# A change to a kernel

A Trainium2 kernel in raw Bass. Each change is traced through the code before it is run; then its result is given, and at the end why.

## The inputs

From the reference program:

~~~python
kernel_name = 'mk_adj_preln_d4_adj_r2_f394b6'
~~~

The reference program's inputs, by name, type and shape:

~~~text
x: float32 [32, 256, 128]
adj: int32 [32, 256, 256]
L0_gnn_W_msg: float32 [128, 128]
L0_gnn_W_upd: float32 [128, 128]
L0_gnn_bias: float32 [128]
L1_gnn_W: float32 [128, 128]
L1_gnn_b: float32 [128]
L1_gnn_a: float32 [64, 1]
L2_gnn_W1: float32 [64, 128]
L2_gnn_b1: float32 [64]
L2_gnn_g1: float32 [64]
L2_gnn_be1: float32 [64]
L2_gnn_W2: float32 [1, 64]
L2_gnn_b2: float32 [1]
L2_gnn_Wg: float32 [128, 128]
L2_gnn_bg: float32 [128]
L2_gnn_gg: float32 [128]
L2_gnn_beg: float32 [128]
L2_gnn_Wt: float32 [128, 256]
L2_gnn_bt: float32 [128]
~~~

## The kernel

This version passes the check below. Parts that the changes do not touch are left out, as marked.

~~~python
from contextlib import ExitStack
import concourse.bass as bass
from concourse import mybir
F32 = mybir.dt.float32
BF16 = mybir.dt.bfloat16
I32 = mybir.dt.int32
ALU = mybir.AluOpType
ACT = mybir.ActivationFunctionType
AX_X = mybir.AxisListType.X
P = 128
B = 32
N = 256
F = 128
T = N // P
HEADS = 4
HD = F // HEADS
MID = 64
HALF = N // 2
GROUPS = 4
ROWS = P // GROUPS
SPAN = ROWS // 2
STEPS = SPAN
CHUNK = GROUPS * T * HALF
WRAP = N + HALF
NEG = -9.0e15
EPS = 1e-5
LEAK = 0.01
SCORE_SCALE = float(F) ** -0.5
RING = 8
LANES = 3
POOL_AT = (0, 1, 3, 4, 6, 8, 9, 11, 12, 14)
DVE_AT = (2, 5, 7, 10, 13, 15)
MADE_AT = (3, 8, 13)
KEPT_AT = (0, 1, 2, 4, 5, 6, 7, 9, 10, 11, 12, 14, 15)
KEPT = len(KEPT_AT)
MADE = len(MADE_AT)
STORE_SLOT = (0, 1, 2, 3, 0, 1, 2, 3, 0, 1, 2, 3, 2)
STORE_SLOTS = 4
COPY_ON_DVE = (1, 6, 11)
STATS_LAG = 3
COPY_LAG = 3
RECT_SLOTS = 6
RECT_ON_DVE = (0, 2, 5, 7, 11)
RECT_ON_ACT = (1, 4, 6, 10, 12, 15)
LEAKY_KEPT = (9, 14)
RECT_AT = tuple(sorted(RECT_ON_DVE + RECT_ON_ACT))
DEPTH = 5
MADE_BEFORE = 2
PAIRS_AHEAD = 8
def wait(eng, sem, count):
    if not isinstance(count, int) or count > 0:
        eng.wait_ge(sem, count)
def sweep(eng, depth, body):
    first = depth + 2 + depth % 2
    for n in range(first):
        body(n, n % 2)
    with eng.Fori(first // 2, B // 2) as pair:
        body(pair * 2, 0)
        body(pair * 2 + 1, 1)
    for n in range(B, B + depth):
        body(n, n % 2)
def turns(eng, depth, body):
    first = 14
    for n in range(first):
        body(n, n % 2, n % 6)
    with eng.Fori(0, (B - first) // 6) as turn:
        for j in range(first, first + 6):
            body(turn * 6 + j, j % 2, j % 6)
    for n in range(B, B + depth):
        body(n, n % 2, n % 6)
def is_kept(k):
    return k in KEPT_AT
def kept_index(k):
    return KEPT_AT.index(k)
def same_slot(m):
    return [i for i in range(KEPT) if STORE_SLOT[i] == STORE_SLOT[m]]
def stores_before(b, m):
    alike = same_slot(m)
    return b * len(alike) + alike.index(m)
def triples(eng, body):
    for b in range(2):
        body(b, b)
    with eng.Fori(0, (B - 2) // 3) as t:
        for j in range(3):
            body(t * 3 + (2 + j), (2 + j) % 3)
def upto(n):
    return min(n, B) if isinstance(n, int) else n
def has(b):
    return not isinstance(b, int) or 0 <= b < B
def build(nc, x, adj, w_msg, w_upd, bias0, w_l1, b_l1, a_l1, w1, b1, g1, be1, w2, b2, wg, bg, gg, beg, wt, bt, out):
    skew = nc.dram_tensor("skew", (T, P, N), F32, kind="Internal")
    kept = nc.dram_tensor("kept", (B * KEPT, P, CHUNK), F32, kind="Internal")
    resid = nc.dram_tensor("resid", (P, B * N), F32, kind="Internal")
    masks = nc.dram_tensor("masks", (P, B * T * N), BF16, kind="Internal")
    with ExitStack() as ctx:
        def sb(name, shape, dt=F32):
            return ctx.enter_context(nc.sbuf_tensor(name, shape, dt))
        def sem(name):
            return ctx.enter_context(nc.semaphore(name))
        XR = sb("XR", [P, B * N])
        MN = sb("MN", [P, B * T * N], BF16)
        HT3 = sb("HT3", [P, B * WRAP])
        YG = sb("YG", [P, B * N])
        H = sb("H", [P, 2, T, F])
        HT = sb("HT", [P, 2, N])
        ARENA = sb("ARENA", [P, 12 * CHUNK])
        def unit(i):
            return ARENA[:, i * CHUNK:(i + 1) * CHUNK]
        PD = [ARENA[:, 2 * i * CHUNK:2 * (i + 1) * CHUNK] for i in range(6)] + [
            YG[:, 2 * i * CHUNK:2 * (i + 1) * CHUNK] for i in range(2)]
        OUTGOING = [YG[:, (4 + i) * CHUNK:(5 + i) * CHUNK] for i in range(STORE_SLOTS)]
        SPARE = MN[:, :].bitcast(F32)
        AFTER = [YG[:, i * CHUNK:(i + 1) * CHUNK] for i in range(8)]
        MD = [ARENA[:, 2 * i * CHUNK:2 * (i + 1) * CHUNK] for i in range(2)] + [YG[:, 0:2 * CHUNK]]
        MADE_OUT = [unit(4), unit(5), AFTER[2]]
        K = [unit(6 + i) for i in range(6)] + [SPARE[:, i * CHUNK:(i + 1) * CHUNK] for i in range(7)]
        RECT = [SPARE[:, 7 * CHUNK:8 * CHUNK]] + AFTER[3:8]
        PR = ARENA[:, 0:4 * CHUNK].rearrange("p (s t n) -> p s t n", s=2, t=T)
        PTA = ARENA[:, 4 * CHUNK:8 * CHUNK].rearrange("p (s t n) -> p s t n", s=2, t=T)
        AJ = unit(8).bitcast(I32).rearrange("p (s n) -> p s n", s=2)
        A01 = unit(9).rearrange("p (s n) -> p s n", s=2)
        ZM = unit(10)[:, 0:2 * T * (F + 1)].rearrange("p (s t f) -> p s t f", s=2, t=T)
        EI = unit(10)[:, 768:768 + 2 * T * HEADS].rearrange("p (s t h) -> p s t h", s=2, t=T)
        ZU = unit(11)[:, 0:2 * T * F].rearrange("p (s n) -> p s n", s=2)
        V = YG[:, 6016:6016 + 2 * T * F].rearrange("p (s t f) -> p s t f", s=2, t=T)
        H1 = YG[:, 3456:3968].rearrange("p (s t f) -> p s t f", s=2, t=T)
        H2 = YG[:, 3968:4480].rearrange("p (s t f) -> p s t f", s=2, t=T)
        HT1 = YG[:, 4480:4992].rearrange("p (s n) -> p s n", s=2)
        HT2 = YG[:, 6544:7056].rearrange("p (s n) -> p s n", s=2)
        XS = YG[:, 4992:5504].rearrange("p (s n) -> p s n", s=2)
        NTS = YG[:, 5504:6016].rearrange("p (s n) -> p s n", s=2)
        XM = YG[:, 512:1024].rearrange("p (s n) -> p s n", s=2)
        BTB = YG[:, 2688:2688 + F]
        WJ = YG[:, 0:HEADS * P].rearrange("p (h i) -> p h i", h=HEADS)
        WV = YG[:, 1024:1024 + F + HEADS]
        WM = YG[:, 2048:2048 + 2 * F].rearrange("p (h d) -> p h d", d=HD)
        W01 = YG[:, 2304:2304 + 2 * F]
        B0 = YG[:, 2560:2560 + F]
        WL1 = WV[:, 0:F]
        BL1 = YG[:, 2816:2816 + F]
        AB = YG[:, 2944:2944 + 2 * HD]
        WGN = YG[:, 3008:3008 + F]
        WTN = YG[:, 3136:3136 + 2 * F]
        SM = sb("SM", [P, 1, T * N])
        PT = sb("PT", [P, 1, T * N])
        BNS = SM[:, 0, 0:STEPS * 12]
        BAG = PT[:, 0, 0:2 * B]
        SQ = PT[:, 0, 2 * B:4 * B]
        SM3 = unit(0).rearrange("p (s n) -> p s n", s=2)
        HR = ARENA[:, 4 * CHUNK:4 * CHUNK + 6 * N].rearrange("p (r t f) -> p r t f", r=6, t=T)
        YL = unit(3)[:, 0:2 * N].rearrange("p (s n) -> p s n", s=2)
        IDB = unit(5)[:, 512:576].bitcast(BF16)
        YT = unit(3)[:, 2 * N:4 * N].rearrange("p (s n) -> p s n", s=2)
        OUT = unit(2)[:, 0:2 * N].rearrange("p (s n) -> p s n", s=2)
        PT3 = unit(1).rearrange("p (s n) -> p s n", s=2)
        SS = HT[:, 0, :]
        STATS = sb("STATS", [P, B * T * 8])
        ST = STATS[:, 0:B * T * 6]
        MS = STATS[:, B * T * 6:B * T * 7]
        VB = STATS[:, B * T * 7:B * T * 8]
        U = STATS[:, :].rearrange("p (t j) -> p t j", t=T)
        VA = HT[:, 0, 0:B * T]
        X0 = SM[:, 0, 0:5 * B * T].rearrange("p (k g) -> p k g", k=5)
        RSTD = sb("RSTD", [P, B * T])
        NBIAS = sb("NBIAS", [P, B * T])
        BY = sb("BY", [P, B * 6])
        MV = sb("MV", [P, 4])
        small = sb("small", [P, 128])
        DEG = small[:, 0:8].rearrange("p (s k t) -> p s k t", s=2, k=2)
        AGL = small[:, 8:24].rearrange("p (l s t k) -> p l s t k", l=2, s=2, t=T)
        CS = small[:, 104:104 + HEADS]
        RDEN = small[:, 108:124].rearrange("p (s g) -> p s g", s=2)
        CONST = small[:, 80:84].rearrange("p (k t) -> p k t", k=2)
        RT = small[:, 84:90].rearrange("p (k t) -> p k t", k=3)
        STL = small[:, 32:80].rearrange("p (l s t k) -> p l s t k", l=2, s=2, t=T)
        mx = sb("mx", [P, 2, 8])
        rs = sb("rs", [P, 2, 8])
        SUMS = rs[:, :, :].rearrange("p a b -> p (a b)")[:, 0:6 * T].rearrange("p (r t) -> p r t", r=6)
        INV = rs[:, 1, 4:8].rearrange("p (s t) -> p s t", s=2)
        ident = sb("ident", [P, P])
        MNB = H[:, 1, :, :].rearrange("p t f -> p (t f)").bitcast(BF16)
        fold = H[:, 0, 0, :]
        ones = sb("ones", [P, P])
        WA = sb("WA", [P, 2 * HEADS])
        CE = sb("CE", [P, 2 * HEADS])
        W1N = YG[0:MID, 7424:7424 + F]
        W1T = sb("W1T", [P, MID])
        PC = sb("PC", [P, 16])
        W2P = sb("W2P", [P, ROWS + SPAN])
        WREL = sb("WREL", [P, ROWS + SPAN])
        WLIN = sb("WLIN", [P, ROWS + SPAN])
        WGT = sb("WGT", [P, F])
        WTT = sb("WTT", [P, 2, F])
        PSUM = ctx.enter_context(nc.psum_tensor("PSUM", [P, 4096], F32))
        PW = [PSUM[:, i * 1024:(i + 1) * 1024] for i in range(4)]
        PS = [PSUM[:, i * 512:(i + 1) * 512] for i in (6, 7)]
        XB = PS[1][:, 0:N]
        AGG = PS[1][:, N:N + 3]
        BANK = [PSUM[:, i * 512:(i + 1) * 512] for i in range(8)]
        ZB = BANK[5]
        VEB = BANK[5][:, 0:T * (F + HEADS)].rearrange("p (t f) -> p t f", t=T)
        AGB = BANK[6].rearrange("p (t f) -> p t f", t=T)
        AVT = BANK[4][:, 0:N]
        SCORE = [PSUM[:, i * 512:i * 512 + N] for i in (4, 5)]
        B1, G1, BE1, W2C, B2C = (PC[:, i:i + 1] for i in range(5))
        BG, GG, BEG = (PC[:, i:i + 1] for i in range(5, 8))
        SCALE1, SHIFT1, C0, SC0 = (PC[:, i:i + 1] for i in range(8, 12))
        SCALEY, SHIFTY = PC[:, 12:13], PC[:, 13:14]
        SHIFTA = PC[:, 14:15]
        def xr(b, t=None):
            return XR[:, bass.ds(b * N, N)] if t is None else XR[:, bass.ds(b * N + t * F, F)]
        def mn(b, t=None):
            return MN[:, bass.ds(b * T * N, T * N)] if t is None else MN[:, bass.ds(b * T * N + t * N, N)]
        X_LOADS = 4
        x_loaded = [sem(f"x_loaded{i}") for i in range(X_LOADS)]
        par_loaded = sem("par_loaded")
        adj_loaded = [sem(f"adj_loaded{i}") for i in range(2)]
        const_made = sem("const_made")
        prep_pe = sem("prep_pe")
        prep_v = sem("prep_v")
        vchain = sem("vchain")
        vstep = sem("vstep")
        pstep = sem("pstep")
        sd_ready = sem("sd_ready")
        sd_root = sem("sd_root")
        pchain = sem("pchain"); h0 = sem("h0"); t0 = sem("t0"); ht0 = sem("ht0"); z0 = sem("z0"); zm0 = sem("zm0"); zu0 = sem("zu0"); a01_ready = sem("a01_ready")
        agg0 = sem("agg0"); deg0 = sem("deg0"); o0 = sem("o0"); xr0 = sem("xr0");
        st1 = sem("st1"); ag1 = sem("ag1"); ln1 = sem("ln1")
        x_var = sem("x_var"); norm_ready = sem("norm_ready"); zub0 = sem("zub0"); xb1 = sem("xb1"); ec1 = sem("ec1"); nt1 = sem("nt1"); xsb2 = sem("xsb2")
        h1 = sem("h1"); t1 = sem("t1"); ht1 = sem("ht1"); ve1 = sem("ve1"); v1 = sem("v1"); ei1 = sem("ei1"); ej1 = sem("ej1")
        zmask = [sem(f"zmask_t{i}") for i in range(T)]; zl = [sem(f"zl_t{i}") for i in range(T)]
        mx1 = [sem(f"mx_t{i}") for i in range(T)]; p1 = [sem(f"p_t{i}") for i in range(T)]
        ptr1 = [sem(f"ptr_{i}") for i in range(2 * T)]; ptc1 = [sem(f"ptc_{i}") for i in range(2 * T)]
        o1 = sem("o1"); r1 = sem("r1"); n1 = sem("n1"); nx1 = sem("nx1"); xr1 = sem("xr1")
        st2 = sem("st2"); ag2 = sem("ag2"); ln2 = sem("ln2")
        h2 = sem("h2"); t2 = sem("t2"); ht2 = sem("ht2"); hw_b = sem("hw_b"); hw2 = sem("hw2"); xs2 = sem("xs2"); hwg2 = sem("hwg2")
        x_saved = [sem(f"x_saved{i}") for i in range(2)]; x_back = sem("x_back"); st3 = sem("st3"); ag3 = sem("ag3"); ln3 = sem("ln3")
        h3 = sem("h3"); t3 = sem("t3"); ht_3 = sem("ht_3")
        ht3 = sem("ht3")
        xb_ready = sem("xb_ready"); mask_made = sem("mask_made"); mask_saved = sem("mask_saved"); mask_in = sem("mask_in"); mask_back = sem("mask_back")
        copied_act = sem("copied_by_act"); copied_dve = sem("copied_by_dve"); stats_agg = sem("stats_agg"); agg_saved = sem("agg_saved")
        diff_pool = sem("diff_pool"); diff_dve = sem("diff_dve"); abs_a = sem("abs_a"); pair_a = sem("pair_a")
        stats_a = sem("stats_a")
        slot_moved = [sem(f"slot_moved{i}") for i in range(KEPT)]
        stored_a, back_b = slot_moved[0:STORE_SLOTS], slot_moved
        consts_b = sem("consts_b")
        diff_b = sem("diff_b"); abs_b = sem("abs_b"); pair_b = sem("pair_b")
        affine_made = sem("affine_made"); leaky_made = sem("leaky_made"); rect_act = sem("rect_act"); rect_dve = sem("rect_dve"); score_b = sem("score_b")
        affine_kept = sem("affine_kept"); leaky_kept = sem("leaky_kept")
        s_out = sem("s_out"); skewed = sem("skewed"); zeroed = sem("zeroed"); u_in = sem("u_in")
        full_b = sem("full_b"); mask_b = sem("mask_b"); own_b = sem("own_b"); max_b = sem("max_b"); exp_b = sem("exp_b"); rec_b = sem("rec_b")
        norm_b = sem("norm_b"); tr_b = sem("tr_b"); trc_b = sem("trc_b");
        yg_b = sem("yg_b"); ygs_b = sem("ygs_b"); by_b = sem("by_b")
        bn_y = sem("bn_y"); yl1 = sem("yl1"); yl2 = sem("yl2"); o2 = sem("o2"); xr2 = sem("xr2")
        g3 = sem("g3"); mx3 = sem("mx3"); e3 = sem("e3"); tr3 = sem("tr3"); pt3 = sem("pt3"); av3 = sem("av3")
        rc3 = sem("rc3"); fin3 = sem("fin3"); stored = [sem(f"stored{i}") for i in range(2)]
        block = ctx.enter_context(nc.Block())
        def ahead(b, k):
            return bass.AP(HT3, b * WRAP + k + 1, [[B * WRAP, P], [P - 1, T], [SPAN, 2 * GROUPS], [1, HALF]])
        def here(b, k):
            return bass.AP(HT3, b * WRAP + k, [[B * WRAP, P], [P, T], [SPAN, 2 * GROUPS], [0, HALF]])
        def here_in_psum(k):
            return bass.AP(PSUM, 7 * 512 + k, [[4096, P], [P, T], [SPAN, 2 * GROUPS], [0, HALF]])
        def pairs(d):
            return d.rearrange("p (m t d) -> p t m d", m=2 * GROUPS, t=T)
        def halves(d):
            return d.rearrange("p (g h c) -> p g h c", g=GROUPS, h=2)
        def lane(phase, k):
            return PW[(phase + k) % LANES]
        def wait_copied(eng, b, k):
            if k in COPY_ON_DVE:
                eng.wait_ge(copied_dve, known(eng, b * len(COPY_ON_DVE) + COPY_ON_DVE.index(k) + 1))
            else:
                by_act = [q for q in KEPT_AT if q not in COPY_ON_DVE]
                eng.wait_ge(copied_act, known(eng, b * len(by_act) + by_act.index(k) + 1))
        def wait_stored(eng, b, m):
            wait(eng, stored_a[STORE_SLOT[m]], stores_before(b, m) * 16)
        def known(eng, value):
            return eng.snap(value) if eng is nc.sync and not isinstance(value, int) else value
        def slot(k):
            return K[kept_index(k)]
        def wait_loaded(eng, b, k):
            m = kept_index(k)
            eng.wait_ge(back_b[m], (b + (1 + B * STORE_SLOT.count(m))) * 16)
        def wait_rect_free(eng, b, k):
            r = RECT_AT.index(k)
            if r >= RECT_SLOTS:
                eng.wait_ge(score_b, b * STEPS + RECT_AT[r - RECT_SLOTS] + 1)
            elif has(b - 1):
                before = max(i for i in range(len(RECT_AT)) if i % RECT_SLOTS == r)
                eng.wait_ge(score_b, (b - 1) * STEPS + RECT_AT[before] + 1)
        def rect_of(k):
            return RECT[RECT_AT.index(k) % RECT_SLOTS]
        params = [
            (W01[:, 0:F], w_msg), (W01[:, F:2 * F], w_upd), (WL1[:, :], w_l1),
            (B0[:, :], bias0.rearrange("(a f) -> a f", a=1).broadcast_to([P, F])),
            (BL1[:, :], b_l1.rearrange("(a f) -> a f", a=1).broadcast_to([P, F])),
            (AB[:, :], a_l1.rearrange("d a -> a d").broadcast_to([P, 2 * HD])),
            (W1N[:, :], w1), (WGN[:, :], wg), (WTN[:, :], wt),
            (BTB[:, :], bt.rearrange("(a f) -> a f", a=1).broadcast_to([P, F])),
            (B2C, b2.rearrange("(a f) -> a f", a=1).broadcast_to([P, 1])),
            (BG, bg.rearrange("(p a) -> p a", a=1)), (GG, gg.rearrange("(p a) -> p a", a=1)),
            (BEG, beg.rearrange("(p a) -> p a", a=1)),
        ]
        for half in range(2):
            rows = slice(half * MID, (half + 1) * MID)
            params += [(PC[rows, 0:1], b1.rearrange("(p a) -> p a", a=1)),
                       (PC[rows, 1:2], g1.rearrange("(p a) -> p a", a=1)),
                       (PC[rows, 2:3], be1.rearrange("(p a) -> p a", a=1)),
                       (PC[rows, 3:4], w2.rearrange("a p -> p a"))]
        @block.sync
        def _(sp):
            def load_x(i):
                per = B // X_LOADS
                src = x[i * per:(i + 1) * per].rearrange("b (t p) f -> p (b t) f", p=P)
                dst = XR[:, i * per * N:(i + 1) * per * N].rearrange("p (g f) -> p g f", f=F)
                sp.dma_start(dst, src).then_inc(x_loaded[i], 16)
            def load_adj(b, s):
                start, used = known(sp, b * (N * N)), known(sp, b - 1)
                wait(sp, a01_ready, used)
                sp.dma_start(AJ[:, s, :].rearrange("p (t j) -> p t j", t=T),
                             bass.AP(adj.tensor, start, [[N, P], [P * N, T], [1, N]])).then_inc(adj_loaded[s], 16)
            def save_resid(b, s):
                sp.wait_ge(xsb2, known(sp, b + 1))
                sp.dma_start(bass.AP(resid, known(sp, b * N), [[B * N, P], [1, N]]), XS[:, s, :]).then_inc(x_saved[s], 16)
            load_x(0)
            load_adj(0, 0)
            load_adj(1, 1)
            for i in range(1, X_LOADS):
                load_x(i)
            def front(n, u):
                if has(n) and not (isinstance(n, int) and n < 2):
                    load_adj(n, u)
                if has(n - 11):
                    save_resid(n - 11, 1 - u)
            sweep(sp, 11, front)
            sp.wait_ge(mask_made, B)
            sp.dma_start(masks[:, :], MN[:, :]).then_inc(mask_saved, 16)
            def keep(b):
                start = known(sp, b * (KEPT * P * CHUNK))
                for m, k in enumerate(KEPT_AT):
                    wait_copied(sp, b, k)
                    sp.dma_start(bass.AP(kept, start + m * P * CHUNK, [[CHUNK, P], [1, CHUNK]]),
                                 OUTGOING[STORE_SLOT[m]]).then_inc(stored_a[STORE_SLOT[m]], 16)
            with sp.Fori(0, B) as b:
                keep(b)
            for i in range(STORE_SLOTS):
                sp.wait_ge(stored_a[i], 16 * B * STORE_SLOT.count(i))
            sp.wait_ge(mask_saved, 16)
            sp.wait_ge(pair_a, 2 * B * STEPS)
            def load_mask(b):
                wait(sp, mask_b, known(sp, b))
                sp.dma_start(MNB, bass.AP(masks, known(sp, b * (T * N)), [[B * T * N, P], [1, T * N]])).then_inc(mask_in, 16)
            def second_pass(b):
                start = known(sp, b * (KEPT * P * CHUNK))
                for m, k in enumerate(KEPT_AT):
                    if has(b - 1):
                        sp.wait_ge(score_b, known(sp, (b - 1) * STEPS + (k + 1)))
                    sp.dma_start(K[m], bass.AP(kept, start + m * P * CHUNK, [[CHUNK, P], [1, CHUNK]])).then_inc(back_b[m], 16)
                if has(b - 1):
                    load_mask(b - 1)
            second_pass(0)
            with sp.Fori(1, B) as b:
                second_pass(b)
            load_mask(B - 1)
            sp.wait_ge(score_b, B * STEPS)
            sp.wait_ge(u_in, 16 * B)
            def rows_and_masks(pair):
                rows, cols = known(sp, pair * (2 * N)), known(sp, pair * (2 * T * N))
                wait(sp, x_back, known(sp, pair * 16))
                sp.dma_start(YG[:, bass.ds(rows, 2 * N)], bass.AP(resid, rows, [[B * N, P], [1, 2 * N]])).then_inc(x_back, 16)
                wait(sp, mask_back, known(sp, pair * 16))
                sp.dma_start(MN[:, bass.ds(cols, 2 * T * N)],
                             bass.AP(masks, cols, [[B * T * N, P], [1, 2 * T * N]])).then_inc(mask_back, 16)
            def store(b, s):
                start, ready = known(sp, b * (N * F)), known(sp, b + 1)
                sp.wait_ge(fin3, ready)
                sp.dma_start(bass.AP(out.tensor, start, [[F, P], [P * F, T], [1, F]]),
                             OUT[:, s, :].rearrange("p (t f) -> p t f", t=T)).then_inc(stored[s], 16)
            for pair in range(PAIRS_AHEAD):
                rows_and_masks(pair)
            with sp.Fori(0, B // 2 - PAIRS_AHEAD) as pair:
                store(pair * 2, 0)
                store(pair * 2 + 1, 1)
                rows_and_masks(pair + PAIRS_AHEAD)
            with sp.Fori(B // 2 - PAIRS_AHEAD, B // 2) as pair:
                store(pair * 2, 0)
                store(pair * 2 + 1, 1)
            for s in range(2):
                sp.wait_ge(stored[s], 16 * (B // 2))
        @block.gpsimd
        def _(pool):
            pool.memset(ident[:, :], 0.0).then_inc(const_made, 1)
            pool.wait_ge(const_made, 1)
            pool.affine_select(out=ident[:, :], in_=ident[:, :], compare_op=ALU.not_equal, fill=1.0,
                               base=0, pattern=[[-1, P]], channel_multiplier=1).then_inc(const_made, 1)
            pool.memset(ones[:, :], 1.0).then_inc(const_made, 1)
            pool.memset(CONST[:, 0, :], EPS).then_inc(const_made, 1)
            pool.memset(CONST[:, 1, :], -0.5).then_inc(const_made, 1)
            pool.wait_ge(const_made, 5)
            links = [0]
            def link(ins):
                links[0] += 1
                ins.then_inc(pchain, 1)
                pool.wait_ge(pchain, links[0])
            def row_norm(which, b, aggregated, ready):
                mean, var = AGL[:, which, b % 2, :, 0], AGL[:, which, b % 2, :, 1]
                pool.wait_ge(aggregated, b + 1)
                link(pool.tensor_tensor(RT[:, 0, :], var, CONST[:, 0, :], ALU.add))
                link(pool.tensor_tensor(RT[:, 1, :], RT[:, 0, :], CONST[:, 1, :], ALU.pow))
                link(pool.tensor_tensor(RT[:, 2, :], RT[:, 1, :], RT[:, 1, :], ALU.mult))
                link(pool.tensor_tensor(RT[:, 2, :], RT[:, 2, :], RT[:, 0, :], ALU.mult))
                link(pool.tensor_scalar(RT[:, 2, :], RT[:, 2, :], -0.5, 1.5, ALU.mult, ALU.add))
                link(pool.tensor_tensor(RSTD[:, b * T:(b + 1) * T], RT[:, 1, :], RT[:, 2, :], ALU.mult))
                link(pool.tensor_tensor(RT[:, 2, :], mean, RSTD[:, b * T:(b + 1) * T], ALU.mult))
                pool.tensor_scalar(NBIAS[:, b * T:(b + 1) * T], RT[:, 2, :], -1.0, 0.0, ALU.mult, ALU.add).then_inc(ready, 1)
            def inverse_root(out, var, n):
                pool.wait_ge(sd_ready, n)
                link(pool.tensor_tensor(RT[:, 0, 0:1], var, CONST[:, 0, 0:1], ALU.add))
                link(pool.tensor_tensor(RT[:, 1, 0:1], RT[:, 0, 0:1], CONST[:, 1, 0:1], ALU.pow))
                link(pool.tensor_tensor(RT[:, 2, 0:1], RT[:, 1, 0:1], RT[:, 1, 0:1], ALU.mult))
                link(pool.tensor_tensor(RT[:, 2, 0:1], RT[:, 2, 0:1], RT[:, 0, 0:1], ALU.mult))
                link(pool.tensor_scalar(RT[:, 2, 0:1], RT[:, 2, 0:1], -0.5, 1.5, ALU.mult, ALU.add))
                pool.tensor_tensor(out, RT[:, 1, 0:1], RT[:, 2, 0:1], ALU.mult).then_inc(sd_root, 1)
# ... lines 425 to 436 left out
            def row_bias(out, bias):
                rows = out.rearrange("p (t f) -> p t f", t=T)
                return pool.tensor_tensor(rows, rows, bias.rearrange("p (a f) -> p a f", a=1).broadcast_to([P, T, F]), ALU.add)
# ... lines 440 to 469 left out
            for b in range(B):
                for k in POOL_AT:
                    wait(pool, pair_a, 2 * (b * STEPS + k - RING + 1))
                    pool.tensor_tensor(pairs(PD[k % RING]), ahead(b, k), here(b, k),
                                       ALU.subtract).then_inc(diff_pool, 1)
# ... lines 475 to 480 left out
            for q in range(MADE_BEFORE):
                pool.wait_ge(pair_a, 2 * ((B - 1) * STEPS + STEPS - RING + q + 1))
                pool.tensor_tensor(pairs(MD[q]), ahead(0, MADE_AT[q]), here(0, MADE_AT[q]), ALU.subtract).then_inc(diff_b, 1)
            inverse_root(small[:, 12:13], small[:, 11:12], 1)
            def gathered(b):
                wait(pool, yg_b, b)
                pool.tensor_copy(H[:, 0, :, :].rearrange("p t f -> p (t f)"), xr(b)).then_inc(hw_b, 1)
            pool.wait_ge(zeroed, 1)
            pool.dma_start(skew[:, :, :].rearrange("t p j -> p t j"), U[:, :, :]).then_inc(skewed, 16)
            for b in range(B):
                pool.wait_ge(s_out, b + 1)
                pool.wait_ge(skewed, b * 32 + 16)
                pool.dma_start(bass.AP(skew, 1, [[N + 1, P], [1, HALF]]), SS[:, 0:HALF]).then_inc(skewed, 16)
                pool.dma_start(bass.AP(skew, P * N + 1, [[N + 1, P], [1, HALF - 1]]), SS[:, HALF + 1:N]).then_inc(skewed, 16)
                pool.wait_ge(skewed, b * 32 + 48)
                wait(pool, own_b, b)
# ... lines 497 to 504 left out
        def _(act):
            for dst, src in params:
                with nc.allow_non_contiguous_dma(reason="a few parameters"):
                    act.dma_start(dst, src).then_inc(par_loaded, 16)
            def normalised(out, b, ready):
                for t in range(T):
                    ins = act.activation(out[:, t, :], xr(b, t), ACT.Relu,
                                         bias=NBIAS[:, bass.ds(b * T + t, 1)], scale=RSTD[:, bass.ds(b * T + t, 1)])
                ins.then_inc(ready, 1)
            def transposed_out(b, s, i):
                act.wait_ge(ptr1[i], b + 1)
                wait(act, o1, b - 1)
                t, half = i // 2, i % 2
                act.activation(PTA[:, s, t, half * 512:(half + 1) * 512], BANK[2 + half], ACT.Copy).then_inc(ptc1[i], 1)
            def exponentials(b, s, t):
                act.wait_ge(mx1[t], b + 1)
                wait(act, r1, b - 1)
                for h in range(HEADS):
                    cols = slice(h * N, (h + 1) * N)
                    ins = act.activation(PR[:, s, t, cols], PR[:, s, t, cols], ACT.Exp,
                                         bias=mx[:, s, t * HEADS + h:t * HEADS + h + 1],
                                         accum_out=rs[:, s, t * HEADS + h:t * HEADS + h + 1])
                ins.then_inc(p1[t], 1)
# ... lines 528 to 585 left out
                    act.wait_ge(ln1, n - 2)
                    wait(act, t1, n - 4)
                    normalised(H1[:, w, :, :], n - 3, h1)
                if has(n):
                    act.wait_ge(t0, n + 1)
                    wait(act, z0, n - 1)
                    act.activation(HT[:, u, :], BANK[7][:, 0:N], ACT.Copy).then_inc(ht0, 1)
                if has(n - 5):
                    exponentials(n - 5, w, 1)
            sweep(act, 10, front)
            for i in range(2):
                act.wait_ge(x_saved[i], 16 * (B // 2))
            def first_pass(b, phase):
                for k in range(STEPS):
                    if k in POOL_AT:
                        act.wait_ge(diff_pool, b * len(POOL_AT) + POOL_AT.index(k) + 1)
                    else:
                        act.wait_ge(diff_dve, b * len(DVE_AT) + DVE_AT.index(k) + 1)
                    act.activation(PD[k % RING], PD[k % RING], ACT.Abs).then_inc(abs_a, 1)
                    if k >= COPY_LAG:
                        take_out(b, phase, k - COPY_LAG)
                    elif has(b - 1):
                        take_out(b - 1, (phase - 1) % LANES, k - COPY_LAG + STEPS)
            def take_out(b, phase, k):
                if is_kept(k) and k not in COPY_ON_DVE:
                    m = kept_index(k)
                    act.wait_ge(stats_a, b * STEPS + k + 1)
                    wait_stored(act, b, m)
                    act.activation(OUTGOING[STORE_SLOT[m]], lane(phase, k), ACT.Copy).then_inc(copied_act, 1)
            triples(act, first_pass)
            def magnitude(b, q):
                act.wait_ge(diff_b, b * MADE + q + 1)
                act.activation(MD[q], MD[q], ACT.Abs).then_inc(abs_b, 1)
            for k in range(STEPS - COPY_LAG, STEPS):
                if k == STEPS - 1:
                    magnitude(0, 0)
                take_out(B - 1, (B - 1) % LANES, k)
            act.wait_ge(consts_b, 1)
            def from_made(b, u, q):
                act.wait_ge(pair_b, b * MADE + q + 1)
                if has(b - 1):
                    act.wait_ge(score_b, (b - 1) * STEPS + MADE_AT[q] + 1)
                act.activation(MADE_OUT[q], PW[(u + q) % 2], ACT.Identity, bias=SHIFT1, scale=SCALE1).then_inc(affine_made, 1)
            def affine(b, k):
                wait_loaded(act, b, k)
                act.activation(slot(k), slot(k), ACT.Identity, bias=SHIFT1, scale=SCALE1).then_inc(affine_kept, 1)
            def rectified(b, *steps):
                for k in steps:
                    wait_loaded(act, b, k)
                    wait_rect_free(act, b, k)
                    act.activation(rect_of(k), slot(k), ACT.Relu, bias=SHIFTA).then_inc(rect_act, 1)
            def second_pass(n, u):
                w = 1 - u
                if has(n - 3):
                    rectified(n - 3, 12)
                    affine(n - 3, 14)
                if has(n - 2):
                    from_made(n - 2, u, 1)
                if has(n - 1) and not (isinstance(n, int) and n == 1):
                    magnitude(n - 1, 0)
                if has(n - 3):
                    rectified(n - 3, 15)
                if has(n - 2):
                    rectified(n - 2, 1)
                    from_made(n - 2, u, 2)
                if has(n - 1):
                    magnitude(n - 1, 1)
                if has(n - 3):
                    b = n - 3
                    act.wait_ge(score_b, (b + 1) * STEPS)
                    if has(b - 1):
                        act.wait_ge(skewed, b * 32 + 16)
                    act.activation(SS[:, :], SCORE[w], ACT.Identity, bias=C0).then_inc(s_out, 1)
                if has(n - 2):
                    rectified(n - 2, 4)
                if has(n - 1):
                    magnitude(n - 1, 2)
                if has(n - 2):
                    affine(n - 2, 9)
                    rectified(n - 2, 6, 10)
                if has(n - 1):
                    from_made(n - 1, w, 0)
                if has(n - 5):
                    act.wait_ge(yg_b, n - 4)
                    act.activation(xr(n - 5), PS[1][:, 0:N], ACT.Identity, bias=BG).then_inc(ygs_b, 1)
                if has(n - 4):
                    act.wait_ge(max_b, n - 3)
                    for t in range(T):
                        ins = act.activation(SM[:, 0, t * N:(t + 1) * N], SM[:, 0, t * N:(t + 1) * N], ACT.Exp,
                                             bias=mx[:, 0, t:t + 1], accum_out=rs[:, 0, t:t + 1])
                    ins.then_inc(exp_b, 1)
            sweep(act, DEPTH, second_pass)
            act.wait_ge(bn_y, 1)
            def back(n, u, r):
# ... lines 680 to 705 left out
        def _(pe):
# ... lines 707 to 713 left out
            def transposes(b, s, bank, h_ready, t_ready):
                pe.wait_ge(h_ready, b + 1)
                for t in range(T):
                    ins = pe.transpose(bank[:, t * P:(t + 1) * P], H[:, s, t, :], ident[:, :])
                ins.then_inc(t_ready, 1)
            def edge(n, sem, count):
                if isinstance(n, int):
                    wait(pe, sem, count)
            def transposed_probabilities(b, s, i):
                t, jt = i // 2, i % 2
                pe.wait_ge(p1[t], b + 1)
                for h in range(HEADS):
                    ins = pe.transpose(BANK[2 + jt][:, h * P:(h + 1) * P],
                                       PR[:, s, t, h * N + jt * P:h * N + (jt + 1) * P], ident[:, :])
                ins.then_inc(ptr1[i], 1)
            def transposes(h, bank):
                for t in range(T):
                    ins = pe.transpose(bank[:, t * P:(t + 1) * P], h[:, t, :], ident[:, :])
                return ins
            def attended(weights, dst, s):
                for jt in range(T):
                    for h in range(HEADS):
                        at = (jt * HEADS + h) * P
                        ins = pe.matmul(dst[h * HD:(h + 1) * HD, :].rearrange("p (t i) -> p t i", t=T), weights(jt, h),
                                        PTA[:, s, :, at:at + P], start=jt == 0, stop=jt == T - 1)
                return ins
# ... lines 740 to 826 left out
            def pair_matmuls(d, channels):
                split = halves(d)
                for c in range(2):
                    for half in range(2):
                        ins = pe.matmul(channels[half * MID:(half + 1) * MID, c * 512:(c + 1) * 512], W1T[:, :],
                                        split[:, 2 * c:2 * c + 2, half, :], start=True, stop=True)
                return ins
            def first_pass(b, phase):
                for k in range(STEPS):
                    before, q = (b, k - LANES) if k >= LANES else (b - 1, k - LANES + STEPS)
                    if has(before):
                        if is_kept(q):
                            wait_copied(pe, before, q)
                        else:
                            pe.wait_ge(stats_a, before * STEPS + q + 1)
                    pe.wait_ge(abs_a, b * STEPS + k + 1)
                    split = halves(PD[k % RING])
                    for c in range(2):
# ... lines 845 to 849 left out
            def made_pair(b, u, q):
                pe.wait_ge(abs_b, b * MADE + q + 1)
                wait(pe, affine_made, b * MADE + q - 1)
                pair_matmuls(MD[q], PW[(u + q) % 2]).then_inc(pair_b, 1)
            last = max(k for k in range(STEPS) if (B - 1 + k) % LANES == 0)
            wait_copied(pe, B - 1, last)
            pe.wait_ge(stats_a, (B - 1) * STEPS + last + 1)
            made_pair(0, 0, 0)
            pe.wait_ge(vstep, 1)
# ... lines 859 to 863 left out
            def score_matmuls(b, u, k):
# ... lines 865 to 880 left out
                for i, (weights, moving) in enumerate(terms):
                    for g in range(GROUPS):
                        ins = pe.matmul(SCORE[u][g * ROWS:(g + 1) * ROWS, :], weights[:, at:at + ROWS],
                                        moving[:, g * N:(g + 1) * N], start=k == 0 and i == 0,
                                        stop=k == STEPS - 1 and i == len(terms) - 1)
                ins.then_inc(score_b, 1)
            def second_pass(n, u):
                w = 1 - u
                def scores(*steps):
                    if has(n - 2):
                        for k in steps:
                            score_matmuls(n - 2, u, k)
                if has(n - 4):
                    b = n - 4
                    pe.wait_ge(u_in, (b + 1) * 16)
                    wait(pe, mask_b, b)
                    for i, other in enumerate((U[:, 0, 0:P], U[:, 1, P:N], U[:, 0, P:N], U[:, 1, 0:P])):
                        ins = pe.transpose(PS[0][:, i * P:(i + 1) * P], other, ident[:, :])
                    ins.then_inc(full_b, 1)
                scores(0, 1, 2, 3)
                if has(n - 5):
                    pe.wait_ge(trc_b, n - 4)
                    pe.wait_ge(hw_b, n - 4)
                    for jt in range(T):
                        ins = pe.matmul(PS[1][:, 0:N], H[:, 0, jt, :], PT[:, 0, jt * N:(jt + 1) * N],
                                        start=jt == 0, stop=jt == T - 1)
                    ins.then_inc(yg_b, 1)
                scores(4)
                if has(n - 1):
                    made_pair(n - 1, w, 1)
                scores(5, 6)
                if has(n - 1):
                    made_pair(n - 1, w, 2)
                scores(7, 8, 9, 10, 11)
                if has(n - 4):
                    pe.wait_ge(norm_b, n - 3)
                    wait(pe, ygs_b, n - 4)
                    for jt in range(T):
                        for it in range(T):
                            ins = pe.transpose(PS[1][:, jt * N + it * P:jt * N + (it + 1) * P],
                                               SM[:, 0, it * N + jt * P:it * N + (jt + 1) * P], ident[:, :])
                    ins.then_inc(tr_b, 1)
                scores(12, 13, 14)
                if has(n) and not (isinstance(n, int) and n == 0):
                    made_pair(n, u, 0)
                scores(15)
            sweep(pe, DEPTH, second_pass)
            def back(n, u, r):
                w = 1 - u
# ... lines 930 to 968 left out
        def _(dve):
            done = [0]
            def chain(ins):
                done[0] += 1
                ins.then_inc(own, 1)
                dve.wait_ge(own, done[0])
            own = vchain
            def ln_stats(b):
                for t in range(T):
                    ins = dve.bn_stats(ST[:, bass.ds((b * T + t) * 6, 6)], xr(b, t))
                return ins
            def input_stats(i):
# ... lines 981 to 1012 left out
            def masked(b, s, t):
                for h in range(HEADS):
                    cols = slice(h * N, (h + 1) * N)
                    ins = dve.scalar_tensor_tensor(PR[:, s, t, cols], PW[0][:, cols], EI[:, s, t, h:h + 1],
                                                   mn(b, t), ALU.add, ALU.add)
                ins.then_inc(zmask[t], 1)
            def leaky_scores(b, s, t):
                dve.wait_ge(zmask[t], b + 1)
                dve.scalar_tensor_tensor(PR[:, s, t, :], PR[:, s, t, :], 0.2, PR[:, s, t, :], ALU.mult,
                                         ALU.max).then_inc(zl[t], 1)
            def row_maximum(b, s, t):
                dve.wait_ge(zl[t], b + 1)
                wait(dve, p1[t], b - 1)
                dve.tensor_reduce(mx[:, s, t * HEADS:(t + 1) * HEADS],
                                  PR[:, s, t, :].rearrange("p (h j) -> p h j", h=HEADS), AX_X, ALU.max,
                                  negate=True).then_inc(mx1[t], 1)
            def row_stats(which, b, s, ready):
                for t in range(T):
                    ins = dve.bn_stats(STL[:, which, s, t, :], xr(b, t))
                ins.then_inc(ready, 1)
            def aggregated(which, s, ready):
                for t in range(T):
                    ins = dve.bn_aggr(AGL[:, which, s, t, :], STL[:, which, s, t, :])
                ins.then_inc(ready, 1)
# ... lines 1037 to 1134 left out
            def first_pass(b, phase):
                for k in range(STEPS):
                    if k == 0:
                        wait(dve, diff_dve, b * len(DVE_AT))
                        dve.tensor_copy(XB, HT3[:, bass.ds(b * WRAP, N)]).then_inc(xb_ready, 1)
                    if k == STATS_LAG and has(b - 1):
                        batch_stats(b - 1)
                    if k == STATS_LAG + 2 and has(b - 1):
                        save_batch_stats(b - 1)
                    if k in DVE_AT:
                        dve.wait_ge(xb_ready, b + 1)
                        wait(dve, pair_a, (b * STEPS + (k - RING + 1)) * 2)
                        dve.tensor_tensor(pairs(PD[k % RING]), ahead(b, k), here_in_psum(k),
                                          ALU.subtract).then_inc(diff_dve, 1)
                    if k >= STATS_LAG:
                        channel_stats(b, phase, k - STATS_LAG)
                    elif has(b - 1):
                        channel_stats(b - 1, (phase - 1) % LANES, k - STATS_LAG + STEPS)
            def channel_stats(b, phase, k):
                if k == 0:
                    wait(dve, stats_agg, b)
                for i in range(2):
                    dve.wait_ge(pair_a, (b * STEPS + k) * 2 + i + 1)
                    ins = dve.bn_stats(BNS[:, k * 12 + i * 6:k * 12 + i * 6 + 6], lane(phase, k)[:, i * 512:(i + 1) * 512])
                ins.then_inc(stats_a, 1)
                if k in COPY_ON_DVE:
                    m = kept_index(k)
                    wait_stored(dve, b, m)
                    dve.tensor_copy(OUTGOING[STORE_SLOT[m]], lane(phase, k)).then_inc(copied_dve, 1)
            def batch_stats(b):
                dve.wait_ge(stats_a, (b + 1) * STEPS)
                wait(dve, agg_saved, b)
                dve.tensor_copy(AGG[:, 2:3], ident[:, 0:1])
                dve.bn_aggr(AGG[:, 0:2], BNS.rearrange("p (g k) -> p g k", k=6)).then_inc(stats_agg, 1)
            def save_batch_stats(b):
                dve.wait_ge(stats_agg, b + 1)
                dve.tensor_copy(BAG[:, bass.ds(b * 2, 2)], AGG[:, 0:2]).then_inc(agg_saved, 1)
            triples(dve, first_pass)
            for k in range(STEPS - STATS_LAG, STEPS):
                channel_stats(B - 1, (B - 1) % LANES, k)
            batch_stats(B - 1)
            save_batch_stats(B - 1)
            dve.wait_ge(abs_a, B * STEPS)
            dve.wait_ge(agg_saved, B)
            sm = small
# ... lines 1180 to 1220 left out
            def made_difference(b, q):
                if has(b - 1):
                    dve.wait_ge(pair_b, (b - 1) * MADE + q + 1)
                dve.tensor_tensor(pairs(MD[q]), ahead(b, MADE_AT[q]), here(b, MADE_AT[q]),
                                  ALU.subtract).then_inc(diff_b, 1)
            def rectified(b, *steps):
                for k in steps:
                    wait_loaded(dve, b, k)
                    wait_rect_free(dve, b, k)
                    dve.tensor_scalar(rect_of(k), slot(k), SHIFTA, 0.0, ALU.add, ALU.max).then_inc(rect_dve, 1)
            def leaky(out, ready):
                dve.scalar_tensor_tensor(out, out, LEAK, out, ALU.mult, ALU.max).then_inc(ready, 1)
            def made_leaky(b, q):
                dve.wait_ge(affine_made, b * MADE + q + 1)
                leaky(MADE_OUT[q], leaky_made)
            def kept_leaky(b, k):
                dve.wait_ge(affine_kept, b * len(LEAKY_KEPT) + LEAKY_KEPT.index(k) + 1)
                leaky(slot(k), leaky_kept)
            def second_pass(n, u):
                early = isinstance(n, int) and n == 0
                if has(n - 2):
                    rectified(n - 2, 5, 7)
                    made_leaky(n - 2, 2)
                    kept_leaky(n - 2, 9)
                if has(n) and not early:
                    made_difference(n, 0)
                if has(n - 2):
                    rectified(n - 2, 11)
                if has(n - 4):
                    dve.wait_ge(exp_b, n - 3)
                    dve.reciprocal(rs[:, 0, 2:2 + T], rs[:, 0, 0:T]).then_inc(rec_b, 1)
                    dve.wait_ge(rec_b, n - 3)
                    for t in range(T):
                        cols = slice(t * N, (t + 1) * N)
                        ins = dve.tensor_scalar(SM[:, 0, cols], SM[:, 0, cols], rs[:, 0, 2 + t:3 + t], None, ALU.mult)
                    ins.then_inc(norm_b, 1)
                if has(n - 1):
                    made_leaky(n - 1, 0)
                if has(n - 5):
                    dve.wait_ge(ygs_b, n - 4)
                    dve.bn_stats(BY[:, bass.ds((n - 5) * 6, 6)], xr(n - 5)).then_inc(by_b, 1)
                if has(n - 1):
                    rectified(n - 1, 0)
                if has(n - 2):
                    kept_leaky(n - 2, 14)
                if has(n) and not early:
                    made_difference(n, 1)
                if has(n - 1):
                    rectified(n - 1, 2)
                if has(n - 4):
                    dve.wait_ge(tr_b, n - 3)
                    wait(dve, yg_b, n - 4)
                    dve.tensor_copy(PT[:, 0, :], PS[1][:, :]).then_inc(trc_b, 1)
                if has(n):
                    made_difference(n, 2)
                if has(n - 1):
                    made_leaky(n - 1, 1)
                if has(n - 3):
                    b = n - 3
                    dve.wait_ge(full_b, b + 1)
                    dve.wait_ge(mask_in, (b + 1) * 16)
                    wait(dve, tr_b, b)
                    dve.tensor_tensor(SM[:, 0, :], PS[0][:, :], MNB, ALU.add).then_inc(mask_b, 1)
                    dve.wait_ge(mask_b, b + 1)
                    dve.tensor_tensor(SM[:, 0, 0:N], SM[:, 0, 0:N], U[:, 0, :], ALU.add)
                    dve.tensor_tensor(SM[:, 0, N + P:2 * N], SM[:, 0, N + P:2 * N], U[:, 1, 0:P], ALU.add)
                    dve.tensor_tensor(SM[:, 0, N:N + P], SM[:, 0, N:N + P], U[:, 1, P:N], ALU.add).then_inc(own_b, 1)
                    dve.wait_ge(own_b, b + 1)
                    dve.tensor_reduce(mx[:, 0, 0:T], SM[:, 0, :].rearrange("p (t j) -> p t j", t=T), AX_X, ALU.max,
                                      negate=True).then_inc(max_b, 1)
            dve.wait_ge(diff_b, MADE_BEFORE)
            sweep(dve, DEPTH, second_pass)
            dve.wait_ge(by_b, B)
            chain(dve.tensor_copy(IDB, ident[:, :]))
            dve.bn_aggr(MV[:, 0:2], BY[:, :].rearrange("p (g k) -> p g k", k=6)).then_inc(sd_ready, 1)
            dve.wait_ge(sd_root, 2)
            chain(dve.tensor_tensor(SCALEY, MV[:, 2:3], GG, ALU.mult))
            chain(dve.tensor_tensor(MV[:, 3:4], MV[:, 0:1], SCALEY, ALU.mult))
            dve.tensor_tensor(SHIFTY, BEG, MV[:, 3:4], ALU.subtract).then_inc(bn_y, 1)
            def back(n, u, r):
                w = 1 - u
                if has(n - 5):
                    dve.wait_ge(g3, n - 4)
                    wait(dve, e3, n - 6)
                    dve.tensor_reduce(mx[:, w, 0:T], BANK[w].rearrange("p (t j) -> p t j", t=T), AX_X, ALU.max,
                                      negate=True).then_inc(mx3, 1)
                if has(n - 9):
                    dve.wait_ge(rc3, n - 8)
                    if not isinstance(n, int) or n >= 11:
                        dve.wait_ge(stored[w], ((n - 9) // 2) * 16 if isinstance(n, int) else (n - 9 - w) * 8)
                    for t in range(T):
                        ins = dve.scalar_tensor_tensor(OUT[:, w, t * F:(t + 1) * F], BANK[4 + w][:, t * F:(t + 1) * F],
                                                       INV[:, w, t:t + 1], xr(n - 9, t), ALU.mult, ALU.add)
                    ins.then_inc(fin3, 1)
                if has(n - 2):
                    dve.wait_ge(st3, n - 1)
                    wait(dve, ln3, n - 3)
                    dve.memset(small[:, 27:28], 0.0)
                    aggregated(0, u, ag3)
                if has(n):
                    dve.wait_ge(yl1, n + 1)
                    wait(dve, o2, n - 1)
                    dve.scalar_tensor_tensor(YT[:, u, :], YL[:, u, :], 0.01, YL[:, u, :], ALU.mult, ALU.max).then_inc(yl2, 1)
                if has(n - 1):
                    dve.wait_ge(x_back, ((n - 1) // 2 + 1) * 16 if isinstance(n, int) else (n - 1 - w) * 8 + 16)
                    dve.wait_ge(o2, n)
                    dve.tensor_tensor(xr(n - 1), YG[:, bass.ds((n - 1) * N, N)], BANK[7][:, 0:N], ALU.add).then_inc(xr2, 1)
                if has(n - 8):
                    dve.wait_ge(av3, n - 7)
                    dve.reciprocal(INV[:, u, :], SUMS[:, (r + 4) % 6, :]).then_inc(rc3, 1)
# ... lines 1331 to 1336 left out
_INS = ['x', 'adj', 'L0_gnn_W_msg', 'L0_gnn_W_upd', 'L0_gnn_bias', 'L1_gnn_W', 'L1_gnn_b', 'L1_gnn_a',
        'L2_gnn_W1', 'L2_gnn_b1', 'L2_gnn_g1', 'L2_gnn_be1', 'L2_gnn_W2', 'L2_gnn_b2', 'L2_gnn_Wg', 'L2_gnn_bg',
        'L2_gnn_gg', 'L2_gnn_beg', 'L2_gnn_Wt', 'L2_gnn_bt']
def kernel(**inputs):
    import numpy as _np
    import concourse.bacc as _bacc
    from concourse import mybir as _mybir
    from concourse.bass_utils import run_bass_kernel_spmd as _run
    nc = _bacc.Bacc("TRN2", target_bir_lowering=False, num_devices=1)
    arrays, args = {}, []
    for name in _INS:
        a = _np.ascontiguousarray(inputs[name])
        arrays[f"in_{name}_dram"] = a
        args.append(nc.dram_tensor(f"in_{name}_dram", a.shape, _mybir.dt.from_np(a.dtype), kind="ExternalInput").ap())
    args.append(nc.dram_tensor("out_dram", (B, N, F), _mybir.dt.float32, kind="ExternalOutput").ap())
# ... lines 1352 to 1355 left out
~~~

## The check

Each version is built for the chip and then run in the instruction-level simulator with its race detector on. The run must end, and the outputs must be finite and agree with the reference within bounds. A version can fail by a data race, a semaphore race, a deadlock, NaN or inf, wrong values, a read of memory that it has not written, or a refusal by the build. The simulator fills memory that was never written with NaN and refuses most reads of bytes that still belong to an earlier tile.

## Change 1, to the kernel above

~~~diff
--- before.py
+++ after.py
@@ -46,6 +46,8 @@
 RECT_AT = tuple(sorted(RECT_ON_DVE + RECT_ON_ACT))
 DEPTH = 5
 MADE_BEFORE = 2
+EARLY_LOADS = 7
+STORE_SEMS = KEPT - 4
 PAIRS_AHEAD = 8
 def wait(eng, sem, count):
     if not isinstance(count, int) or count > 0:
@@ -113,7 +115,7 @@
         AFTER = [YG[:, i * CHUNK:(i + 1) * CHUNK] for i in range(8)]
         MD = [ARENA[:, 2 * i * CHUNK:2 * (i + 1) * CHUNK] for i in range(2)] + [YG[:, 0:2 * CHUNK]]
         MADE_OUT = [unit(4), unit(5), AFTER[2]]
-        K = [unit(6 + i) for i in range(6)] + [SPARE[:, i * CHUNK:(i + 1) * CHUNK] for i in range(7)]
+        K = [SPARE[:, i * CHUNK:(i + 1) * CHUNK] for i in range(EARLY_LOADS)] + [unit(6 + i) for i in range(KEPT - EARLY_LOADS)]
         RECT = [SPARE[:, 7 * CHUNK:8 * CHUNK]] + AFTER[3:8]
         PR = ARENA[:, 0:4 * CHUNK].rearrange("p (s t n) -> p s t n", s=2, t=T)
         PTA = ARENA[:, 4 * CHUNK:8 * CHUNK].rearrange("p (s t n) -> p s t n", s=2, t=T)
@@ -242,7 +244,7 @@
         diff_pool = sem("diff_pool"); diff_dve = sem("diff_dve"); abs_a = sem("abs_a"); pair_a = sem("pair_a")
         stats_a = sem("stats_a")
         slot_moved = [sem(f"slot_moved{i}") for i in range(KEPT)]
-        stored_a, back_b = slot_moved[0:STORE_SLOTS], slot_moved
+        stored_a, back_b = slot_moved[STORE_SEMS:], slot_moved
         consts_b = sem("consts_b")
         diff_b = sem("diff_b"); abs_b = sem("abs_b"); pair_b = sem("pair_b")
         affine_made = sem("affine_made"); leaky_made = sem("leaky_made"); rect_act = sem("rect_act"); rect_dve = sem("rect_dve"); score_b = sem("score_b")
@@ -281,7 +283,7 @@
             return K[kept_index(k)]
         def wait_loaded(eng, b, k):
             m = kept_index(k)
-            eng.wait_ge(back_b[m], (b + (1 + B * STORE_SLOT.count(m))) * 16)
+            eng.wait_ge(back_b[m], (b + (1 + B * STORE_SLOT.count(m - STORE_SEMS))) * 16)
         def wait_rect_free(eng, b, k):
             r = RECT_AT.index(k)
             if r >= RECT_SLOTS:
@@ -342,24 +344,28 @@
                     wait_copied(sp, b, k)
                     sp.dma_start(bass.AP(kept, start + m * P * CHUNK, [[CHUNK, P], [1, CHUNK]]),
                                  OUTGOING[STORE_SLOT[m]]).then_inc(stored_a[STORE_SLOT[m]], 16)
-            with sp.Fori(0, B) as b:
+            def load(b, m):
+                start = known(sp, b * (KEPT * P * CHUNK))
+                sp.dma_start(K[m], bass.AP(kept, start + m * P * CHUNK, [[CHUNK, P], [1, CHUNK]])).then_inc(back_b[m], 16)
+            with sp.Fori(0, B - 1) as b:
                 keep(b)
+            sp.wait_ge(mask_saved, 16)
+            for m in range(EARLY_LOADS):
+                load(0, m)
+            keep(B - 1)
             for i in range(STORE_SLOTS):
                 sp.wait_ge(stored_a[i], 16 * B * STORE_SLOT.count(i))
-            sp.wait_ge(mask_saved, 16)
             sp.wait_ge(pair_a, 2 * B * STEPS)
             def load_mask(b):
                 wait(sp, mask_b, known(sp, b))
                 sp.dma_start(MNB, bass.AP(masks, known(sp, b * (T * N)), [[B * T * N, P], [1, T * N]])).then_inc(mask_in, 16)
             def second_pass(b):
-                start = known(sp, b * (KEPT * P * CHUNK))
                 for m, k in enumerate(KEPT_AT):
-                    if has(b - 1):
-                        sp.wait_ge(score_b, known(sp, (b - 1) * STEPS + (k + 1)))
-                    sp.dma_start(K[m], bass.AP(kept, start + m * P * CHUNK, [[CHUNK, P], [1, CHUNK]])).then_inc(back_b[m], 16)
-                if has(b - 1):
-                    load_mask(b - 1)
-            second_pass(0)
+                    sp.wait_ge(score_b, known(sp, (b - 1) * STEPS + (k + 1)))
+                    load(b, m)
+                load_mask(b - 1)
+            for m in range(EARLY_LOADS, KEPT):
+                load(0, m)
             with sp.Fori(1, B) as b:
                 second_pass(b)
             load_mask(B - 1)
~~~

### Trace

1. Hunks in diff order.
 - Constants: `EARLY_LOADS = 7`, `STORE_SEMS = KEPT - 4` = 9.
 - `K`: entries 0..6 become SPARE chunks 0..6 (MN bytes); entries 7..12 become `unit(6)`..`unit(11)` of ARENA.
 - `stored_a` becomes `slot_moved[9:]`; `back_b` is still all 13.
 - `wait_loaded`: the count uses `m - STORE_SEMS`.
 - SP stream: a `load` helper; `keep` for 0..30 in the loop; `mask_saved` wait; seven early loads of batch 0; `keep(31)`; then the old store and `pair_a` waits; `second_pass` without its `has(b - 1)` tests; loads 7..12 of batch 0.

2. Sizes of the new `K`. CHUNK = 4*2*128 = 1024 fp32. MN is 32*2*256 = 16384 bf16, which is 8192 fp32, or 8 chunks. SPARE chunks 0..6 are K, and chunk 7 is `RECT[0]`. Units 6..11 are six chunks for m = 7..12, and 7 + 6 = 13 = KEPT. The set of bytes is the old one, with entries permuted, and `slot(k)` is the only printed consumer besides the SP loads. MD uses units 0..3 and YG chunks 0..1; MADE_OUT uses units 4, 5 and YG chunk 2. There is no overlap.

3. Semaphore numbering. STORE_SLOT holds 0 three times, 1 three times, 2 four times and 3 three times. `slot_moved[12:]` would be one semaphore, but the slice starts at 9, so it gives 9, 10, 11, 12: four entries for slots 0..3. Does `wait_loaded` add the right base? m = 0..8 gives `count` of a negative number, 0, so the threshold is (b+1)*16. m = 9: slot 0, (b+1+96)*16. m = 10: the same. m = 11: slot 2, (b+1+128)*16. m = 12: slot 3, (b+1+96)*16. The totals after all stores are 1536, 1536, 2048 and 1536, and the first load adds 16: 1552, 1552, 2064 and 1552. These match.

4. Can an early load satisfy a store wait, or the reverse? Early loads increment `slot_moved[0..6]`; stores increment 9..12. The sets are disjoint, so `keep(31)`'s stores in flight cannot feed any `back_b[0..6]` wait, and the early loads cannot feed `wait_stored`. Under the old numbering slots 0..3 would have mixed; the renumbering removes that.
 Loads of m = 9..12 come after `sp.wait_ge(stored_a[i], 16 * B * STORE_SLOT.count(i))`. The last ACT and DVE waits on these semaphores preceded the copies that SP waited for in `keep(31)`, so they are ordered before the load increments. Closed.

5. Do the early loads read DRAM that has landed? `load(0, m)` for m = 0..6 reads `kept` rows 0..6. The Trainium skill's DMA page says that two DMAs on one queue are not ordered and that only the completion semaphore orders them. SP itself has not waited on `stored_a` at that point, so the chain must go through the copiers.
 Slot 0: m = 0, 4, 8 of batch 0 are its stores. ACT, before the copy for batch 1, m = 0, waits `stores_before(1, 0) * 16` = 48, which is all three.
 Slot 1: m = 1, 5, 9 are k = 1, 6, 11, all DVE; the copy for batch 1, m = 1 waits 48.
 Slot 2: m = 2, 6, 10, 12; batch 1, m = 2 waits 64.
 Slot 3: m = 3, 7, 11; batch 1, m = 3 waits 48.
 SP in `keep(1)` waits for each of those copies through `wait_copied`, before the loop ends at batch 30. So every batch-0 store is complete and observed transitively before the first early load. Can the shared store semaphore fill from two stores in flight? No: the next store of a slot needs a copy, and the copy waited for the previous store, so one is in flight per slot.

6. `keep(31)` writes rows 403..415 of `kept` while early loads read rows 0..6. The DRAM ranges are disjoint. It reads OUTGOING, which is YG chunks 4..7; early loads write MN only. Disjoint.

7. Who still uses MN when an early load writes it? The save `sp.dma_start(masks[:, :], MN[:, :])` reads all of MN; `sp.wait_ge(mask_saved, 16)` now stands before the early loads, and one DMA uses this semaphore, so 16 is the full count.
 The attention reads `mn(b, t)` in DVE's `masked`. Those instructions precede DVE's `triples(dve, first_pass)`; the skill gives VectorE a strict FIFO, and SP has waited on `copied_dve` up to batch 30 (for k = 11, 30*3+3 = 93). The readers are therefore behind SP.
 Mask writers: `mask_made` has reached B before the save. Any Pool or PE front work is ahead of `diff_pool` and `pair_a` increments, which ACT and DVE consumed before the copies SP observed.

8. Does anything in the first pass touch MN, now that the loads overlap batch 31? Printed operands: PD (ARENA and YG 0..7 chunks), HT3, XB and the lanes in PSUM, BNS in SM, BAG in PT, AGG, `ident`, OUTGOING. None is MN. Pool's `MD[q]` writes after the pass go to units 0..3. `RECT[0]`, SPARE chunk 7, lies outside the seven early chunks. The left-out DVE block (1180 to 1220) lies after `dve.wait_ge(abs_a, B * STEPS)`; it is not printed, so nothing is built on it.

9. Are units 6..11 free at the later loads? They are PD[3..5]. `sp.wait_ge(pair_a, 2 * B * STEPS)` = 1024 still stands before `for m in range(EARLY_LOADS, KEPT)`, so PE's last reads of PD are complete, and with them ACT's Abs writes that PE waited for.

10. Steady second pass. b = 1, m = 0, k = 0: SP waits `score_b` >= 1, then loads K[0]. b = 1, m = 12, k = 15: waits 16, then `load_mask(0)`. b = 31, m = 7, k = 9: waits 30*16+10 = 490, then loads unit 6. The waits and order equal the removed ones, because the calls with b >= 1 always satisfied `has(b - 1)`. The load of batch b+1 into a slot waits for the score of batch b that consumed it, so each `back_b[m]` has one load in flight. `load_mask` for 0..30 is in the loop, and `load_mask(B - 1)` follows: 32 increments, none lost.

11. Does the new order create a cycle? `keep(31)` needs copies of batch 31, which need `stored_a` counts from earlier stores and `pair_a`; none needs a back load. The early loads wait on nothing beyond `mask_saved`, already issued. ACT reaches batch 0's `wait_loaded` only after its own `take_out(B - 1, ...)`. Did the old `second_pass(0)` have a wait now lost? With b = 0, `has(-1)` is false, so it had none. No cycle.

12. Build legality. `keep(B - 1)` gets an int: `known` returns it unchanged, `wait_copied` gets an int count, and the AP start is an int. `load` now snaps once per slot in the loop, giving 13 more short-lived values; the offset range is unchanged. The end of `Fori(0, B - 1)` is a plain constant. No SBUF or PSUM growth. Each `load` is an SBUF write of 1024 contiguous fp32 per partition from SP, the same shape as before.

13. After the second pass, `rows_and_masks` overwrites MN behind `sp.wait_ge(score_b, B * STEPS)`. That wait covers every consumer of K in either memory, so the permutation does not expose the back stage.

14. Weighing. The riskiest new access is the early read of `kept` with no direct wait on `stored_a`; it closes through `wait_stored` in the copiers and `wait_copied` in `keep(1)`. Second is the write into MN during batch 31, closed by `sp.wait_ge(mask_saved, 16)` and the copy waits of batch 30. The semaphore thresholds agree for all 13 slots. The remaining doubt is in the left-out lines and the extra snapped values. The forecast is that the version passes.

Verdict before the run: it passes the check (chance of passing: 93 in 100).

### Result

The version failed with a data race.

~~~text
RaceCondition: Single-core race (core 0)
WRITE(YG) without proper synchronization with prior op READ(YG) that updates slot_moved11 to 2048, but this WRITE only waited on slot_moved11 >= 2032. The prior op is SDMA packets on HWDGE queue of SP (qSPDynamicHW) engines 0,1,2,3,4,5,6,7,8,9,10,11,12,13,14,15 (#488 on engine 0).
Prior Instruction I-303 :  SP DMACopy wait:S[copied_by_act]>=320 out=[dt.float32@kept_set+54394880:[[1024, 128], [1, 1024]]] in=[dt.float32@YG_set+6144:[[8192, 128], [1, 1024]]] queue=qSPDynamicHW mode=Copy oob_is_err=True cce_op=AluOpType.bypass single_packet=False ant_dge_precooked=True  update:S[slot_moved11]+=16
Current Instruction I-13052 : DVE TensorScalarPtr wait:S[slot_moved4]>=16 out=[dt.float32@YG_set+6144:[[8192, 128], [1, 1024]]] in=[dt.float32@MN_set+4096:[[8192, 128], [1, 1024]], dt.float32@PC_set+14:[[16, 128], [1, 1]], 0] op0=AluOpType.add reverse0=False op1=AluOpType.max reverse1=False apply_transpose=False is_tensor_scalar_addr=False is_scalar_tensor_tensor=False is_tensor_tensor_scan=False negate_second_output=False  update:S[rect_dve]++1
~~~

## Trying a fix

DVE writes YG column 6144 after waiting only for `slot_moved4` >= 16, while the last store on `slot_moved11`, which raises it from 2032 to 2048, may still read those bytes. `RECT` takes `AFTER[3:8]`, so entries 2 to 5 are `OUTGOING[0]` to `OUTGOING[3]`. Step k = 5 has m = 4 and r = 4: it reads `K[4]` and writes `OUTGOING[2]`, which `keep(31)` stores last as m = 12. Formerly every back load followed SP's full `stored_a` waits, so `wait_loaded` also freed these chunks. `load(0, m)` before `keep(B - 1)` removed that. The same slip hits k = 2 on DVE and k = 4 and 6 on ACT. Each first write of entries 2 to 5 needs its slot's full store count; `wait_rect_free` serves both engines, and the loads stay early.

~~~diff
--- before.py
+++ after.py
@@ -292,4 +292,6 @@
                 before = max(i for i in range(len(RECT_AT)) if i % RECT_SLOTS == r)
                 eng.wait_ge(score_b, (b - 1) * STEPS + RECT_AT[before] + 1)
+            elif r > 1:
+                eng.wait_ge(stored_a[r - 2], 16 * B * STORE_SLOT.count(r - 2))
         def rect_of(k):
             return RECT[RECT_AT.index(k) % RECT_SLOTS]
~~~

For batch 0, k = 2, 4, 5 and 6 wait for 1536, 1536, 2048 and 1536, the full store totals; later writers follow through `score_b`. The loads that raise `slot_moved9` to `slot_moved12` further come after SP's waits for those same totals, so no uncounted increment races. All copies precede the second pass on both engines, so no cycle forms. `RECT[1]` is freed by the last `pair_a` and `stats_a` waits. A left-out line that leaned on the old load order is the remaining risk. Chance of passing: 90 in 100.

The patched version passed the check.

The run confirms that the patched version passes; it was not run on a chip. The patch cures the fault and keeps the early loads. "The same slip hits k = 2 on DVE and k = 4 and 6 on ACT" is false for all three. For k = 2 and 4 the m = 10 store, awaited by ACT, already orders the reads of m = 8 and 9. For k = 6 ACT first runs `affine(n - 2, 9)`, which waits for the load of m = 7, and SP issues that load after its full `stored_a` waits. So "Each first write of entries 2 to 5 needs its slot's full store count" asks too much: only entry 4, written at k = 5, lacked an order, and the other three waits add spare order. One wait on DVE for `stored_a[2]` >= 2048 before `sweep(dve, DEPTH, second_pass)` would also serve.

## Why change 1 failed

The deciding rule comes from the Trainium skill's DMA page: a DMA is known to be finished with its bytes once its semaphore has reached the full count. Before the change SP's `stored_a` waits stood in front of every back load, so a load's completion carried that knowledge to DVE and ACT. A chip could be harmed too: a late store would write rectified values into `kept`. Whether the timing ever allows it is not run.

The trace in hindsight. Step 2 listed K, MD and MADE_OUT and ended "There is no overlap", without comparing `RECT` with `OUTGOING`. Step 6 placed OUTGOING on "YG chunks 4..7" but tested only the early loads against it. Step 8 checked MN and mentioned `RECT[0]` alone; it also gave PD "YG 0..7 chunks", where the `PD` line takes only YG chunks 0 to 3. Step 11 asked about waits inside the old `second_pass(0)` and missed what its position after the `stored_a` waits gave the consumers.

The `RECT` line beside the `OUTGOING` line shows the overlap, and `wait_rect_free` waited for nothing at b = 0 below `RECT_SLOTS`. Of the four chunks, one was exposed: `OUTGOING[2]`, written at k = 5. The chunk of k = 6 has m = 11 as its last store, which comes after m = 10, but ACT has by then waited in `affine(0, 9)` for `slot_moved7`, whose load follows SP's full `stored_a` waits. For k = 2 and k = 4 the last stores, m = 8 and m = 9, precede m = 10 on the same rings, where a later packet's write comes after an earlier packet's read. ACT awaits m = 10 before copying m = 12, and DVE waits for `affine_made` before k = 2.

Step 12 also miscounts: a loop trip formerly made one start value and now makes 13, so 12 more. The semaphore arithmetic of step 3 recounts correctly.

To carry over. When a load is moved ahead of a wait, list every engine that waits on that load's semaphore and check each buffer it then writes, not only the load's destination, against the DMAs the skipped wait used to cover.
